# A change to a kernel

A Trainium2 kernel in raw Bass. Each change is traced through the code before it is run; then its result is given, and at the end why.

## The kernel

This version passes the check below. Parts that the changes do not touch are left out, as marked.

~~~python
from contextlib import ExitStack
import concourse.bass as bass
from concourse import mybir
F32 = mybir.dt.float32
F32R = mybir.dt.float32r
U8 = mybir.dt.uint8
U32 = mybir.dt.uint32
ALU = mybir.AluOpType
ACT = mybir.ActivationFunctionType
AX = mybir.AxisListType
P = 128
BATCH, SEQ, C = 16, 256, 128
T = BATCH * SEQ
TILES = T // P
CT = 4
CH = CT * P
NCH = T // CH
HB = 4
LN_EPS = 1e-5
LIN_EPS = 1e-15
NE = 8
NH = 16
D = C // NH
# ... lines 24 to 26 left out
BT = SEQ // P
# ... lines 28 to 30 left out
def stats_vector(v, nc, b, s, layer):
    done = s["stats"]
    n = 0
    mean, diff, var, sd, r, t = (b.ln[:, k, :] for k in range(6))
# ... lines 35 to 41 left out
    nc.vector.tensor_tensor(diff, diff, diff, ALU.mult).then_inc(done, 1)
    nc.vector.tensor_scalar(var, var, 1.0 / C, LN_EPS, ALU.mult, ALU.add).then_inc(done, 1)
    v.wait_ge(done, 6)
    nc.vector.scalar_tensor_tensor(var, diff, 0.25, var, ALU.mult, ALU.add).then_inc(s["var"], 1)
    v.wait_ge(s["sd"], 1)
    nc.vector.reciprocal(r, sd).then_inc(done, 1)
    v.wait_ge(done, 7)
    nc.vector.tensor_tensor(t, r, r, ALU.mult).then_inc(done, 1)
    v.wait_ge(done, 8)
    nc.vector.tensor_tensor(t, t, var, ALU.mult).then_inc(done, 1)
    v.wait_ge(done, 9)
    nc.vector.tensor_scalar(t, t, -0.5, 1.5, ALU.mult, ALU.add).then_inc(done, 1)
    v.wait_ge(done, 10)
    nc.vector.tensor_tensor(r, r, t, ALU.mult).then_inc(done, 1)
# ... lines 56 to 59 left out
def normalise(nc, b, out, tile):
    return nc.vector.tensor_scalar(out, b.x[:, tile, :], b.ln[:, 0, tile], b.ln[:, 4, tile],
                                   ALU.subtract, ALU.mult)
# ... lines 63 to 65 left out
FFN_XT, FFN_Y, FFN_YT = 4, 5, 6
def ffn_tensor(pe, nc, b, s):
    bank = b.banks
    def turn_x(c):
        pe.wait_ge(s["xn_ready"], c + 1)
        if not (isinstance(c, int) and c == 0):
            pe.wait_ge(s["x_split"], c)
        for j in range(CT):
            mm = pe.transpose(bank[:, FFN_XT, P * j:P * j + P], b.xn[:, j, :], b.ident[:, :])
        mm.then_inc(s["xt_full"], 1)
    def first(c):
        pe.wait_ge(s["x_split"], c + 1)
# ... lines 78 to 83 left out
    def middle(c, m):
        for k in range(HB):
# ... lines 86 to 89 left out
            mm = pe.matmul(bank[:, m, :], w, b.h_lo[:, k, :], start=False, stop=k == HB - 1)
        mm.then_inc(s["z_full"], 1)
    def last(c):
        pe.wait_ge(s["y_copied"], c + 1)
        for k in range(HB):
            pe.wait_ge(s["z_split"], 8 * c + 5 + k)
            pe.matmul(bank[:, FFN_Y, :], b.k2[:, k, :], b.g_hi[:, k, :], start=k == 0, stop=False)
            mm = pe.matmul(bank[:, FFN_Y, :], b.k2[:, k, :], b.g_lo[:, k, :], start=False, stop=k == HB - 1)
        mm.then_inc(s["y_full"], 1)
    def turn_y(c):
        pe.wait_ge(s["y_copied"], c + 2)
        pe.wait_ge(s["x_added"], c + 1)
        for j in range(CT):
            mm = pe.transpose(bank[:, FFN_YT, P * j:P * j + P], b.y[:, P * j:P * j + P], b.ident[:, :])
        mm.then_inc(s["yt_full"], 1)
# ... lines 105 to 125 left out
def ffn_scalar(act, nc, b, s):
    bank = b.banks
    stats_scalar(act, nc, b, s)
    act.sem_inc(s["y_copied"], 1)
    def x_hi(c):
        act.wait_ge(s["xt_full"], c + 1)
        nc.scalar.copy(b.xh[:, :], bank[:, FFN_XT, :]).then_inc(s["x_hi"], 1)
# ... lines 133 to 135 left out
    def y_copy(c):
        act.wait_ge(s["y_full"], c + 1)
# ... lines 138 to 158 left out
def ffn_vector(v, nc, b, s, layer):
    bank = b.banks
    stats_vector(v, nc, b, s, layer)
    v.sem_inc(s["x_added"], 1)
    def xn(c):
        if not (isinstance(c, int) and c == 0):
            v.wait_ge(s["xt_full"], c)
        for j in range(CT):
            ins = normalise(nc, b, b.xn[:, j, :], bass.ds(c * CT + j, 1))
        ins.then_inc(s["xn_ready"], 1)
    def x_lo(c):
        v.wait_ge(s["x_hi"], c + 1)
        nc.vector.tensor_tensor(b.xl[:, :], bank[:, FFN_XT, :], b.xh[:, :].bitcast(F32),
                                ALU.subtract).then_inc(s["x_split"], 1)
    def relu_lo(n, m, hi, lo):
        v.wait_ge(s["z_hi"], n + 1)
        nc.vector.scalar_tensor_tensor(lo[:, m, :], bank[:, m, :], 0.0, hi[:, m, :].bitcast(F32),
                                       ALU.max, ALU.subtract).then_inc(s["z_split"], 1)
    def add(c):
        v.wait_ge(s["yt_full"], c + 1)
        xs = b.xc[:, bass.ds(c, 1), :]
        nc.vector.tensor_tensor(xs, xs, bank[:, FFN_YT:FFN_YT + 1, :], ALU.add).then_inc(s["x_added"], 1)
        v.wait_ge(s["x_added"], c + 2)
        for j in range(CT):
            nc.vector.bn_stats(b.bn[:, bass.ds(c * CT + j, 1), :], b.x[:, bass.ds(c * CT + j, 1), :]).then_inc(b.bn_done, 1)
# ... lines 184 to 201 left out
            relu_lo(8 * i + 16 + m, m, b.h_hi, b.h_lo)
    relu_lo(8 * NCH - 4, 0, b.g_hi, b.g_lo)
    add(NCH - 2)
    for m in range(1, HB):
# ... lines 206 to 221 stand in the diff
                t = 2 * half + j
# ... lines 223 to 229 stand in the diff
                t = 2 * e + j
# ... lines 231 to 252 stand in the diff
    with act.Fori(0, NCH) as c:
        act.wait_ge(s["xt_full"], c + 1)
        nc.scalar.copy(b.xT[:, :], bank[:, LIN_XT, :]).then_inc(s["xt_ready"], 1)
        for half in range(2):
            act.wait_ge(s["kv_full"], 2 * c + half + 1)
            nc.scalar.activation(b.kv[:, 2 * half:2 * half + 2, 0:256],
                                 bank[:, LIN_KV + half, :].rearrange("p (t f) -> p t f", t=2),
# ... lines 260 to 310 stand in the diff
        sp.dma_start(b.w1_raw[:, :], b.W1[bass.ds(e, 1), :, :].rearrange("o c h -> (o c) h")).then_inc(s["weights_in"], 16)
        sp.dma_start(b.w2_raw[:, :, :],
                     b.W2[bass.ds(e, 1), :, :].rearrange("o (k p) c -> p (o k) c", p=P)).then_inc(s["weights_in"], 16)
def moe_gpsimd(pool, nc, b, s):
    w2 = b.w2_raw[:, :, :].rearrange("p k c -> p (k c)")
    def split(e, half, part):
        raw, w_hi, w_lo = ((b.w1_raw[:, :], b.w1h[:, half, :], b.w1l[:, half, :]) if part % 2 == 0 else
                           (w2, b.w2h[:, half, :], b.w2l[:, half, :]))
        if part < 2:
            nc.gpsimd.tensor_copy(w_hi, raw).then_inc(s["weights_hi"], 1)
        else:
            pool.wait_ge(s["weights_hi"], 2 * e + part - 1)
            nc.gpsimd.tensor_tensor(w_lo, raw, w_hi.bitcast(F32), ALU.subtract).then_inc(s["weights_split"], 1)
    def hi(n):
        pool.wait_ge(s["z_gelu"], HB * n + HI_GPSIMD + 1 + HB)
        pool.wait_ge(s["h_used"], HB * n + HI_GPSIMD + 1)
        pool.sem_inc(s["passed"], 1)
        nc.gpsimd.tensor_copy(b.h_hi[:, HI_GPSIMD, :], b.h_raw[:, HI_GPSIMD, :]).then_inc(s["hi_gpsimd"], 1)
    def expert(e, half):
        hi(NCH * e)
        pool.wait_ge(s["weights_in"], 32 * (e + 1) + 32)
        pool.wait_ge(s["h_used"], HB * NCH * e + HB)
        pool.sem_inc(s["passed"], 1)
# ... lines 334 to 338 left out
    pool.sem_inc(s["weights_split"], 2)
    pool.wait_ge(s["weights_in"], 32)
# ... lines 341 to 343 left out
    with pool.Fori(0, NE // 2 - 1) as pair:
        expert(2 * pair + 1, 1)
        expert(2 * pair + 2, 0)
    with pool.Fori(0, NCH) as c:
        hi(NCH * (NE - 1) + c)
def moe_tensor(pe, nc, b, s):
    bank = b.banks
# ... lines 351 to 368 stand in the diff
        xh, xl = b.xh_all[:, bass.ds(c * CH, CH)], b.xl_all[:, bass.ds(c * CH, CH)]
        pe.matmul(bank[:, m, :], wh, xh, start=True, stop=False)
        pe.matmul(bank[:, m, :], wl, xh, start=False, stop=False)
        pe.matmul(bank[:, m, :], wh, xl, start=False, stop=True).then_inc(s["z_full"], 1)
    def second(n, parity, m, half):
        y = bank[:, MOE_Y[parity], :]
# ... lines 375 to 381 left out
    def turn_y(n, parity):
        pe.wait_ge(s["y_copied"], n + 1 + 2)
        pe.wait_ge(s["x_added"], n + 1)
        for j in range(CT):
            mm = pe.transpose(bank[:, MOE_YT[parity], P * j:P * j + P], b.y[:, P * j:P * j + P], b.ident[:, :])
        mm.then_inc(s["yt_full"], 1)
    def step(e, c, parity, half, edge=None):
# ... lines 389 to 391 left out
        for m in range(HB):
# ... lines 393 to 396 left out
            second(n, parity, m, half)
            if m == 1 and edge != "start":
                turn_y(n - 1, 1 - parity)
    def expert(e, half, start=False, last=False):
        step(e, 0, 0, half, "start" if start else None)
        step(e, 1, 1, half)
        with pe.Fori(1, NCH // 2 - 1) as i:
            step(e, 2 * i, 0, half)
# ... lines 405 to 411 stand in the diff
    expert(0, 0, start=True)
    with pe.Fori(0, NE // 2 - 1) as pair:
        expert(2 * pair + 1, 1)
        expert(2 * pair + 2, 0)
    expert(NE - 1, 1, last=True)
    turn_y(NE * NCH - 1, 1)
def moe_scalar(act, nc, b, s):
    bank = b.banks
# ... lines 420 to 432 stand in the diff
        act.sem_inc(s["passed"], 1)
        nc.scalar.activation(b.h_raw[:, m, :], bank[:, m, :], ACT.Gelu,
                             bias=b.b1[:, bass.ds(4 * e + m, 1)]).then_inc(s["z_gelu"], 1)
    def hi(n, m):
        act.wait_ge(s["z_gelu"], HB * n + m + 1 + HB)
        act.wait_ge(s["h_used"], HB * n + m + 1)
        act.sem_inc(s["passed"], 1)
        nc.scalar.copy(b.h_hi[:, m, :], b.h_raw[:, m, :]).then_inc(s["hi_scalar"], 1)
# ... lines 441 to 447 left out
    def y_copy(n, e, parity):
        act.wait_ge(s["h_used"], HB * n + HB + HB)
        act.wait_ge(s["yt_full"], n + 1)
        act.sem_inc(s["passed"], 1)
        nc.scalar.activation(b.y[:, :], bank[:, MOE_Y[parity], :], ACT.Identity,
                             bias=b.b2[:, bass.ds(e, 1)]).then_inc(s["y_copied"], 1)
    def expert(e, last=False):
        with act.Fori(0, NCH // 2 - 1) as i:
            for parity in range(2):
                n = NCH * e + 2 * i + parity
                blocks(n + 1, e)
                y_copy(n, e, parity)
        blocks(NCH * e + NCH - 1, e)
        y_copy(NCH * e + NCH - 2, e, 0)
        if not last:
            blocks(NCH * e + NCH, e + 1)
        y_copy(NCH * e + NCH - 1, e, 1)
    blocks(0, 0)
# ... lines 466 to 486 stand in the diff
                                b.br[:, None, :].to_broadcast([P, CT, NE]), ALU.add).then_inc(s["lg_ready"], 1)
        v.wait_ge(s["lg_ready"], c + 2)
        v.sem_inc(s["passed"], 1)
# ... lines 490 to 528 stand in the diff
        elif m == HI_VECTOR:
            v.wait_ge(s["hi_vector"], n + 1)
        else:
            v.wait_ge(s["hi_gpsimd"], n + 1)
        nc.vector.tensor_tensor(b.h_lo[:, m, :], b.h_raw[:, m, :], b.h_hi[:, m, :].bitcast(F32),
                                ALU.subtract).then_inc(s["h_split"], 1)
    def hi(n):
        v.wait_ge(s["z_gelu"], HB * n + HI_VECTOR + 1 + HB)
        v.wait_ge(s["h_used"], HB * n + HI_VECTOR + 1)
        v.sem_inc(s["passed"], 1)
        nc.vector.tensor_copy(b.h_hi[:, HI_VECTOR, :], b.h_raw[:, HI_VECTOR, :]).then_inc(s["hi_vector"], 1)
    def add(n, e, c, parity):
        v.wait_ge(s["yt_full"], n + 2)
        v.wait_ge(s["x_added"], n + 2)
        for j in range(CT):
            xs = b.x[:, bass.ds(c * CT + j, 1), :]
            ins = nc.vector.scalar_tensor_tensor(xs, bank[:, MOE_YT[parity]:MOE_YT[parity] + 1, P * j:P * j + P],
# ... lines 546 to 551 stand in the diff
        if e is not None:
            add(n - 1, e, c, parity)
        hi(n + 1)
        lo(n + 1, 2)
        lo(n + 1, 3)
    def expert(e, previous):
# ... lines 558 to 560 left out
        with v.Fori(0, NCH // 2 - 1) as i:
            step(n + 2 * i + 2, e, 2 * i + 1, 1)
            step(n + 2 * i + 3, e, 2 * i + 2, 0)
    lo(0, 0)
    lo(0, 1)
# ... lines 566 to 571 stand in the diff
    n = NCH * (NE - 1)
    step(n, NE - 2, NCH - 1, 1)
    step(n + 1, NE - 1, 0, 0)
    with v.Fori(0, NCH // 2 - 2) as i:
        step(n + 2 * i + 2, NE - 1, 2 * i + 1, 1)
        step(n + 2 * i + 3, NE - 1, 2 * i + 2, 0)
# ... lines 578 to 586 stand in the diff
S_BANK, ST_BANK, PV_BANK = 0, 2, 6
QK = 96
S_SLOTS, ST_SLOTS, PV_SLOTS = 2, 2, 2
P_SLOTS = 6
def maxima(kind, g):
    return [("max", kind, g, h, t) for h in range(4 if kind in ("rec", "rnext") else 2) for t in range(BT)]
def step_order(own, mid, rec, prep, fin):
    kinds = (["own"] if own else []) + (["rec"] if rec else [])
# ... lines 595 to 661 left out
    before, last = pairs[-2], pairs[-1]
# ... lines 663 to 688 left out
    def add(self, key, k=1):
        self.n[key] = self.n.get(key, 0) + k
# ... lines 691 to 721 left out
STAGES = ("own", "mid", "rec", "fin", "prep")
def walk(k, stages, body, e=0):
    own, mid, rec, fin, prep = (name in stages for name in STAGES)
    k.own, k.mid, k.rec, k.fin, k.prep = own, mid, rec, fin, prep
# ... lines 726 to 730 left out
        k.add(name, int(name in stages))
# ... lines 732 to 737 left out
    before = dict(k.n)
# ... lines 739 to 756 left out
def att_tensor(pe, nc, b, s):
    bank = b.banks
# ... lines 759 to 765 left out
    def body(what, kind, g, u, t, e):
# ... lines 767 to 791 left out
        elif what == "turn":
            pe.wait_ge(s["shift_cols"], k.mark["shift_" + kind] + 1)
            cols = b.m_rec if kind in ("rec", "rnext") else b.m_own
            for j in range(BT):
                mm = pe.transpose(bank[:, st, tiles[j]], cols[:, j, 32 * g:32 * g + P].bitcast(F32), b.ident[:, :])
# ... lines 797 to 800 left out
        elif what == "unit":
# ... lines 802 to 805 left out
            for n in range(4):
# ... lines 807 to 812 left out
                mm = pe.matmul(bank[:, st + n // 2, SEQ * (n % 2):SEQ * (n % 2) + SEQ], lhs, rhs,
# ... lines 814 to 816 left out
        elif what == "pv":
# ... lines 818 to 822 left out
            for j in range(4):
# ... lines 824 to 826 left out
                mm = pe.matmul(bank[32 * j:32 * j + 32, pv_bank, 0:SEQ], val, b.p[:, first + j // 2, at:at + SEQ],
# ... lines 828 to 830 left out
        elif what == "flip":
            pe.wait_ge(s["pv_saved"], k.at("flip") + 1)
            for j in range(BT):
                mm = pe.transpose(bank[:, pv_bank, SEQ + P * j:SEQ + P * j + P],
# ... lines 835 to 839 left out
        elif what == "past":
            for n in range(PAST * BT):
                out = bank[:, st, P * n:P * n + P]
                pe.matmul(out, b.pastT[:, P * n:P * n + P], b.wrv[:, :], start=True, stop=False)
                mm = pe.matmul(out, b.ones[0:1, 0:P], b.brv[0:1, :], start=False, stop=True)
# ... lines 845 to 854 left out
        elif what == "prep" and kind == "x":
            pe.wait_ge(s["xn_ready"], k.at("prep") + 1)
            for j in range(BT):
                mm = pe.transpose(bank[:, st, tiles[j]], b.xn[:, j, :], b.ident[:, :])
            mm.then_inc(s["st_full"], 1)
            k.mark["xT"] = k.at("st")
        elif what == "prep" and kind == "v":
            for j in range(BT):
                mm = pe.matmul(bank[:, st, tiles[j]], b.xT[:, tiles[j]], b.wv[:, :], start=True, stop=True)
            mm.then_inc(s["st_full"], 1)
        elif what == "own" and kind == "ctx":
            pe.wait_ge(s["normed"], k.mark["flip_own"] + 1 + PV_SLOTS)
            for j in range(BT):
                mm = pe.transpose(bank[:, st, tiles[j]], b.ctx[:, j, :], b.ident[:, :])
# ... lines 869 to 873 left out
        elif what == "fin" and kind == "ctx":
            pe.wait_ge(s["normed"], k.mark["flip_start"] + PV_SLOTS)
            for j in range(BT):
                mm = pe.transpose(bank[:, st, tiles[j]], b.rctx[:, j, :], b.ident[:, :])
# ... lines 878 to 889 left out
def att_scalar(act, nc, b, s):
    bank = b.banks
# ... lines 892 to 944 left out
    nc.scalar.copy(b.k_own[QK:P, :, :], b.sel[QK:P, 0:NH, None].to_broadcast([32, NH, SEQ])).then_inc(s["sel_ready"], 1)
# ... lines 946 to 948 left out
def att_gpsimd(pool, nc, b, s):
    pool.wait_ge(b.loaded["att"], 16 * b.n_loads["att"])
    k = Counts()
    def body(what, kind, g, u, t, e):
        if what == "keep":
            if k.fin:
                pool.wait_ge(s["mix"], 3 * k.at("fin") + 3)
            if k.rec:
                pool.wait_ge(s["kept"], k.at("mid"))
                pool.sem_inc(s["passed"], 1)
                nc.gpsimd.tensor_copy(b.out_older[:, :], b.out_kept[:, :]).then_inc(s["kept_older"], 1)
                pool.wait_ge(s["kept_older"], k.at("rec") + 1)
            if k.mid:
                pool.wait_ge(s["st_free"], k.mark["out"] + 1 + ST_SLOTS)
                pool.sem_inc(s["passed"], 1)
# ... lines 964 to 966 left out
        elif kind == "k":
            pool.wait_ge(s["s_free"], k.at("s") + 1 + S_SLOTS)
            pool.sem_inc(s["passed"], 1)
            for h in range(4):
                out = b.k_rec[0:QK, 4 * g + h, :] if what == "past" else b.k_own[0:QK, 4 * g + h, :]
                width = PAST * SEQ if what == "past" else SEQ
                ins = nc.gpsimd.tensor_scalar(out, b.k_parts[0:QK, g, 0:width].bitcast(F32), b.headmask[0:QK, h:h + 1],
                                              1.0, ALU.mult, ALU.mult)
            ins.then_inc(s["masked"], 1)
    run_prologue(k, body)
    run_steps(pool, k, body)
def att_vector(v, nc, b, s, layer):
    bank = b.banks
    stats_vector(v, nc, b, s, layer)
    v.sem_inc(s["s_free"], S_SLOTS)
    v.sem_inc(s["normed"], PV_SLOTS)
    v.wait_ge(b.loaded["att"], 16 * b.n_loads["att"])
    nc.vector.tensor_copy(b.k_rec[QK:P, :, :].rearrange("p h (a n) -> p (h a) n", a=PAST),
                          b.sel[QK:P, NH:NH + NH * PAST, None].to_broadcast([32, NH * PAST, SEQ])).then_inc(s["sel_ready"], 1)
    nc.vector.tensor_scalar(b.bg[:, :], b.bg[:, :], 0.5, None, ALU.mult).then_inc(s["half_bg"], 1)
    k = Counts()
    def xn(entry):
        for j in range(BT):
            ins = normalise(nc, b, b.xn[:, j, :], bass.ds(entry * BT + j, 1))
        ins.then_inc(s["xn_ready"], 1)
    xn(0)
    def body(what, kind, g, u, t, e):
# ... lines 994 to 1000 left out
        elif what == "shift":
# ... lines 1002 to 1007 left out
            nc.vector.tensor_tensor(lo, mx[:, :, :], hi.bitcast(F32), ALU.subtract).then_inc(s["shift_cols"], 1)
        elif what == "norm":
            xn(e + 1)
        elif kind in ("k", "q", "rq"):
# ... lines 1012 to 1017 left out
            nc.vector.scalar_tensor_tensor(part, src[rows, 0:width], bias[rows, g:g + 1], part.bitcast(F32),
                                           ALU.add, ALU.subtract).then_inc(s["s_free"], 1)
        elif what == "flip":
# ... lines 1021 to 1024 left out
            inv = b.inv[:, slot, :, :]
            nc.vector.reciprocal(inv[:, :, :, None], acc[:, :, :, D:D + 1]).then_inc(s["inv"], 1)
            v.wait_ge(s["inv"], n + 1)
            ctx = b.ctx if kind == "own" else b.rctx
            out = ctx[:, :, 32 * g:32 * g + 32].rearrange("p j (h d) -> p j h d", d=D)
            inv = inv[:, :, :, None].to_broadcast([P, BT, 4, D])
            if kind == "own" or u == 0:
                nc.vector.tensor_tensor(out, acc[:, :, :, 0:D], inv, ALU.mult).then_inc(s["normed"], 1)
            else:
                nc.vector.tensor_tensor(b.rec_tmp[:, :, :, :], acc[:, :, :, 0:D], inv, ALU.mult).then_inc(s["scaled"], 1)
# ... lines 1035 to 1038 left out
        elif what == "fin" and kind == "gate":
# ... lines 1040 to 1042 left out
            nc.vector.tensor_tensor(b.mixd[:, :], b.rcT[:, :], b.out_older[:, :], ALU.subtract).then_inc(s["mix"], 1)
            v.wait_ge(s["mix"], n + 1)
            v.wait_ge(s["st_free"], k.at("st") + 1 + ST_SLOTS)
            nc.vector.scalar_tensor_tensor(b.mixd[:, :], b.th[:, :], 1.0, b.mixd[:, :],
                                           ALU.add, ALU.mult).then_inc(s["mix"], 1)
            v.wait_ge(s["mix"], n + 2)
            nc.vector.scalar_tensor_tensor(b.mixd[:, :], b.mixd[:, :], 0.5, b.out_older[:, :],
                                           ALU.mult, ALU.add).then_inc(s["mix"], 1)
        elif what == "fin" and kind == "mix":
            v.wait_ge(s["s_full"], k.at("s") + 1)
            tile = (e - 3) * BT + g
            xs = b.x[:, bass.ds(tile, 1), :]
            nc.vector.tensor_tensor(xs, xs, src[:, None, 0:P], ALU.add).then_inc(s["s_free"], 1)
            v.wait_ge(s["s_free"], k.at("s") + 1 + S_SLOTS)
            nc.vector.bn_stats(b.bn[:, bass.ds(tile, 1), :], xs).then_inc(b.bn_done, 1)
    run_prologue(k, body)
    run_steps(v, k, body)
def macaron(nc, a, out):
    with ExitStack() as ctx:
        def sb(name, shape, dt=F32):
            return ctx.enter_context(nc.sbuf_tensor(name, shape, dt))
        def sems(prefix, names):
            return {n: ctx.enter_context(nc.semaphore(f"{prefix}_{n}")) for n in names}
# ... lines 1066 to 1071 left out
        b.xn = sb("xn", [P, CT, C])
        b.xT = sb("xT", [P, CH])
        b.bn = sb("bn", [P, TILES, 6])
        b.ln = sb("ln", [P, 6, TILES])
        b.ident = sb("ident", [P, P])
        b.ones = sb("ones", [1, P])
# ... lines 1078 to 1082 left out
        b.xh_all, b.xl_all = wide[:, 0:T], wide[:, T:2 * T]
# ... lines 1084 to 1086 left out
        b.xl = sb("xl", [P, CH], F32R)
        b.k0u = sb("k0u", [P, 2, 512], U8)
        b.k1u = sb("k1u", [P, HB, 512], U8)
        b.k2u = sb("k2u", [P, HB, C], U8)
        b.k0f = b.y
        b.k0 = sb("k0", [P, 512], F32R)
        b.k1 = sb("k1", [P, HB, 512], F32R)
        b.k2 = sb("k2", [P, HB, C], F32R)
        b.sc = sb("sc", [P, 16])
        b.ffn_scale = b.sc[:, 15:16]
# ... lines 1097 to 1103 stand in the diff
        b.kv = work[:, 0:3 * CH].rearrange("p (t n) -> p t n", t=CT)
        b.kvm = work[:, 3 * CH:4 * CH].rearrange("p (e n) -> p e n", e=2)
        b.rec, b.ratio, b.qT = (work[:, n * CH:(n + 1) * CH] for n in (4, 5, 6))
        b.wr = sb("wr", [P, NE])
        b.br = sb("br", [P, NE])
        b.b1 = sb("b1", [P, NE * HB])
        b.b2 = sb("b2", [P, NE])
        b.iota8 = sb("iota8", [P, NE])
        b.w1_raw = sb("w1_raw", [P, 512])
        b.w2_raw = sb("w2_raw", [P, HB, C])
        b.w1h, b.w1l, b.w2h, b.w2l = (sb(n, [P, 2, 512], F32R) for n in ("w1h", "w1l", "w2h", "w2l"))
# ... lines 1115 to 1123 stand in the diff
        b.bq, b.bk, b.brq, b.brk = (sb(n, [QK, NG]) for n in ("bq", "bk", "brq", "brk"))
        b.wv, b.wrv, b.wo = (sb(n, [P, C]) for n in ("wv", "wrv", "wo"))
        b.wg = sb("wg", [P, 2, C])
        b.brv = sb("brv", [1, C])
        b.bv, b.bo, b.bg = (sb(n, [P, 1]) for n in ("bv", "bo", "bg"))
# ... lines 1129 to 1140 left out
        b.inv = sb("inv", [P, 2, BT, 4])
        b.rec_tmp = sb("rec_tmp", [P, BT, 4, D])
        b.ctx, b.rctx = sb("ctx", [P, BT, C]), sb("rctx", [P, BT, C])
        b.outT = sb("outT", [P, SEQ])
        b.out_kept, b.out_older = b.wkv0[:, :], b.blockmask[:, :]
        b.th, b.mixd, b.ctxT = b.y[:, 0:SEQ], b.y[:, SEQ:2 * SEQ], b.xT[:, SEQ:2 * SEQ]
        b.rcT = b.xn[:, BT:2 * BT, :].rearrange("p j f -> p (j f)")
        loads = {
            "ffn": [(b.k0u[:, :, :], a["L0_ffn_k0"].rearrange("(h p) n -> p h n", p=P)),
                    (b.k1u[:, :, :], a["L0_ffn_k1"].rearrange("(k p) n -> p k n", p=P)),
# ... lines 1151 to 1157 stand in the diff
            "att": [(b.wq[:, :, :], a["wq_rep"]), (b.wk[:, :, :], a["wk_rep"]), (b.wrq[:, :, :], a["wrq_rep"]),
                    (b.wrk[:, :, :], a["wrk_rep"]), (b.bq[:, :], a["bq_rep"]), (b.bk[:, :], a["bk_rep"]),
                    (b.brq[:, :], a["brq_rep"]), (b.brk[:, :], a["brk_rep"]),
                    (b.wv[:, :], a["L1_attn_Wv"]), (b.wrv[:, :], a["L1_attn_Wrv"]), (b.wo[:, :], a["L1_attn_Wo"]),
# ... lines 1162 to 1165 left out
                   + [(dst[:, :], a[n].rearrange("(p o) -> p o", o=1)) for dst, n in
                      ((b.bv, "L1_attn_bv"), (b.bo, "L1_attn_bo"), (b.bg, "L1_attn_bg"))],
        }
        b.n_loads = {name: len(group) for name, group in loads.items()}
        b.loaded = sems("loaded", loads)
        b.W1, b.W2 = a["L1_ffn_W1"], a["L1_ffn_W2"]
        x_in = [ctx.enter_context(nc.semaphore(f"x_in{c}")) for c in range(NCH)]
        b.bn_done = ctx.enter_context(nc.semaphore("bn_done"))
        x_out = ctx.enter_context(nc.semaphore("x_out"))
        setup = sems("setup", ["signs", "abs", "diff", "weights", "fills"])
        layer_sems = [sems("ffn_a", FFN_SEMS), sems("lin", LIN_SEMS), sems("ffn_b", FFN_SEMS),
                      sems("moe_a", MOE_SEMS), sems("att", ATT_SEMS), sems("moe_b", MOE_SEMS)]
        ffn_a, lin, ffn_b, moe_a, att, moe_b = layer_sems
        block = ctx.enter_context(nc.Block())
        x_dram = a["L0_attn_x"].rearrange("e (j p) f -> p (e j) f", p=P)
        out_dram = out.rearrange("e (j p) f -> p (e j) f", p=P)
        @block.sync
        def _(sp):
            for c in range(NCH):
                sp.dma_start(b.x[:, CT * c:CT * c + CT, :], x_dram[:, CT * c:CT * c + CT, :]).then_inc(x_in[c], 16)
            for name in ("lin", "moe", "att"):
                for dst, src in loads[name]:
                    sp.dma_start(dst, src).then_inc(b.loaded[name], 16)
# ... lines 1189 to 1196 stand in the diff
        def _(act):
            for dst, src in loads["ffn"]:
                act.dma_start(dst, src).then_inc(b.loaded["ffn"], 16)
            ffn_scalar(act, nc, b, ffn_a)
            lin_scalar(act, nc, b, lin)
            ffn_scalar(act, nc, b, ffn_b)
            act.wait_ge(b.loaded["moe"], 16 * b.n_loads["moe"])
            moe_scalar(act, nc, b, moe_a)
            act.wait_ge(b.loaded["att"], 16 * b.n_loads["att"])
            att_scalar(act, nc, b, att)
            moe_scalar(act, nc, b, moe_b)
        @block.gpsimd
        def _(pool):
            nc.gpsimd.memset(b.ones[:, :], 1.0).then_inc(setup["fills"], 1)
            nc.gpsimd.memset(b.kv[:, :, 2 * C:3 * C], 1.0).then_inc(setup["fills"], 1)
            nc.gpsimd.memset(b.v_own[:, :, :, D:D + 1], 1.0).then_inc(setup["fills"], 1)
            nc.gpsimd.memset(b.v_rec[:, :, :, D:D + 1], 1.0).then_inc(setup["fills"], 1)
            nc.gpsimd.memset(b.v_own[:, :, :, D + 1:VW], 0.0).then_inc(setup["fills"], 1)
# ... lines 1215 to 1220 stand in the diff
            moe_gpsimd(pool, nc, b, moe_b)
        @block.tensor
        def _(pe):
            pe.wait_ge(b.loaded["ffn"], 16 * b.n_loads["ffn"])
            pe.wait_ge(setup["weights"], 3)
            ffn_tensor(pe, nc, b, ffn_a)
            pe.wait_ge(b.loaded["lin"], 16 * b.n_loads["lin"])
            pe.wait_ge(setup["fills"], 8)
            lin_tensor(pe, nc, b, lin)
            ffn_tensor(pe, nc, b, ffn_b)
            pe.wait_ge(b.loaded["moe"], 16 * b.n_loads["moe"])
# ... lines 1232 to 1235 left out
        def _(v):
            v.wait_ge(b.loaded["ffn"], 16 * b.n_loads["ffn"])
# ... lines 1238 to 1242 left out
            nc.vector.tensor_tensor(sign, pos, neg, ALU.subtract).then_inc(setup["signs"], 1)
            v.wait_ge(setup["signs"], 3)
            nc.vector.tensor_scalar(twice, sign, 2.0, None, ALU.mult).then_inc(setup["signs"], 1)
            nc.vector.tensor_scalar(minus, sign, -1.0, None, ALU.mult).then_inc(setup["signs"], 1)
            nc.vector.tensor_tensor(b.sc[:, 13:15], s01, sign, ALU.mult).then_inc(setup["abs"], 1)
            nc.vector.tensor_tensor(b.k0f[:, :], b.k0u[:, 0, :], b.k0u[:, 1, :], ALU.subtract).then_inc(setup["diff"], 1)
            v.wait_ge(setup["signs"], 5)
            v.wait_ge(setup["abs"], 1)
            nc.vector.scalar_tensor_tensor(b.sc[:, 13:14], b.sc[:, 13:14], 2.0, b.sc[:, 14:15],
                                           ALU.mult, ALU.mult).then_inc(setup["abs"], 1)
            v.wait_ge(setup["abs"], 2)
            nc.vector.tensor_tensor(b.ffn_scale, b.sc[:, 13:14], b.sc[:, 2:3], ALU.mult).then_inc(setup["abs"], 1)
            v.wait_ge(setup["diff"], 1)
            nc.vector.tensor_scalar(b.k0[:, :], b.k0f[:, :], twice[:, 0:1], None, ALU.mult).then_inc(setup["weights"], 1)
            nc.vector.tensor_scalar(b.k1[:, :, :], b.k1u[:, :, :], twice[:, 1:2], minus[:, 1:2],
                                    ALU.mult, ALU.add).then_inc(setup["weights"], 1)
            nc.vector.tensor_scalar(b.k2[:, :, :], b.k2u[:, :, :], 2.0, -1.0, ALU.mult, ALU.add).then_inc(setup["weights"], 1)
            v.wait_ge(setup["abs"], 3)
            for c in range(NCH):
                v.wait_ge(x_in[c], 16)
                for t in range(CT * c, CT * c + CT):
                    nc.vector.bn_stats(b.bn[:, t, :], b.x[:, t, :]).then_inc(b.bn_done, 1)
            ffn_vector(v, nc, b, ffn_a, 0)
            v.wait_ge(b.loaded["lin"], 16 * b.n_loads["lin"])
# ... lines 1267 to 1276 stand in the diff
    from concourse.bass_utils import run_bass_kernel_spmd
    def grouped(w):
        w = np.asarray(w).reshape(C, NG, 32)
        return np.concatenate([w, w, w], axis=2)
    def grouped_bias(v):
        v = np.asarray(v).reshape(NG, 32).T
# ... lines 1283 to 1294 stand in the diff
    arrays["past_t"] = given["L1_attn_past_states"].reshape(PAST * SEQ, C).T
    for name, w, bias in (("q", "Wq", "bq"), ("k", "Wk", "bk"), ("rq", "Wrq", "brq"), ("rk", "Wrk", "brk")):
        arrays[f"w{name}_rep"] = grouped(given["L1_attn_" + w])
        arrays[f"b{name}_rep"] = grouped_bias(given["L1_attn_" + bias])
    f = np.arange(P)
    arrays["ident"] = np.eye(P, dtype=np.float32)
    mask = (f[:, None] // 4 == f[None, :] // 4).astype(np.float32)
    arrays["blockmask"] = np.concatenate([mask, mask], axis=1)
    arrays["iota8"] = np.tile(np.arange(NE, dtype=np.float32), (P, 1))
# ... lines 1304 to 1322 left out
~~~

## The check

Each version is built for the chip and then run in the instruction-level simulator with its race detector on. The run must end, and the outputs must be finite and agree with the reference within bounds. A version can fail by a data race, a semaphore race, a deadlock, NaN or inf, wrong values, a read of memory that it has not written, or a refusal by the build. The simulator fills memory that was never written with NaN and refuses most reads of bytes that still belong to an earlier tile.

## Change 1, to the kernel above

~~~diff
--- before.py
+++ after.py
@@ -206,16 +206,19 @@
         relu_lo(8 * NCH - 4 + m, m, b.g_hi, b.g_lo)
     add(NCH - 1)
 LIN_SEMS = STATS_SEMS + ["xn_ready", "xt_full", "xt_ready", "q_full", "q_ready", "kv_full", "kv_ready",
-                         "sum_full", "sum_ready", "ratio_full", "den", "inv", "ratio_ready", "y_full", "x_added"]
+                         "sum_full", "sum_ready", "ratio_full", "den", "inv", "ratio_ready", "y_full", "biased",
+                         "x_added"]
 LIN_XT, LIN_Q, LIN_KV, LIN_SUM, LIN_NUM = 0, 1, 2, 4, 6
 def lin_tensor(pe, nc, b, s):
     bank = b.banks
-    with pe.Fori(0, NCH) as c:
+    def turn_x(c):
         pe.wait_ge(s["xn_ready"], c + 1)
-        pe.wait_ge(s["x_added"], c + 1)
+        if not (isinstance(c, int) and c == 0):
+            pe.wait_ge(s["x_added"], c)
         for j in range(CT):
             mm = pe.transpose(bank[:, LIN_XT, P * j:P * j + P], b.xn[:, j, :], b.ident[:, :])
         mm.then_inc(s["xt_full"], 1)
+    def keys_values(c):
         pe.wait_ge(s["xt_ready"], c + 1)
         for half in range(2):
             for j in range(2):
@@ -223,7 +226,9 @@
                 mm = pe.matmul(bank[:, LIN_KV + half, 256 * j:256 * j + 256], b.xT[:, P * t:P * t + P],
                                b.wkv0[:, :], start=True, stop=True)
             mm.then_inc(s["kv_full"], 1)
+    def queries():
         pe.matmul(bank[:, LIN_Q, :], b.wq0[:, :], b.xT[:, :], start=True, stop=True).then_inc(s["q_full"], 1)
+    def sums(c):
         for e in range(2):
             pe.wait_ge(s["kv_ready"], 2 * c + e + 1)
             for j in range(2):
@@ -231,22 +236,39 @@
                 mm = pe.matmul(bank[:, LIN_SUM + e, 0:256], b.kv[:, t, 0:P], b.kv[:, t, P:3 * P],
                                start=j == 0, stop=j == 1)
             mm.then_inc(s["sum_full"], 1)
+    def attend(c):
         pe.wait_ge(s["q_ready"], c + 1)
         for e in range(2):
             pe.wait_ge(s["sum_ready"], 2 * c + e + 1)
             rhs = b.qT[:, SEQ * e:SEQ * e + SEQ]
             pe.matmul(bank[:, LIN_NUM + e, SEQ:2 * SEQ], b.kvm[:, e, P:2 * P], rhs, start=True, stop=True)
-            pe.matmul(bank[:, LIN_NUM + e, 0:SEQ], b.kvm[:, e, 0:P], rhs,
-                      start=True, stop=True).then_inc(s["ratio_full"], 1)
-        for e in range(2):
-            pe.wait_ge(s["ratio_ready"], 2 * c + e + 1)
-            for j in range(2):
-                t = 2 * e + j
-                pe.matmul(bank[:, LIN_XT, P * t:P * t + P], b.ratio[:, P * t:P * t + P], b.wp0[:, :],
-                          start=True, stop=False)
-                mm = pe.matmul(bank[:, LIN_XT, P * t:P * t + P], b.ones[0:1, 0:P], b.pb0[0:1, :],
-                               start=False, stop=True)
+            mm = pe.matmul(bank[:, LIN_NUM + e, 0:SEQ], b.kvm[:, e, 0:P], rhs, start=True, stop=True)
+        mm.then_inc(s["ratio_full"], 1)
+    def project(c):
+        pe.wait_ge(s["ratio_ready"], c + 1)
+        for t in range(CT):
+            mm = pe.matmul(bank[:, LIN_XT, P * t:P * t + P], b.ratio[:, P * t:P * t + P], b.wp0[:, :],
+                           start=True, stop=True)
         mm.then_inc(s["y_full"], 1)
+    turn_x(0)
+    keys_values(0)
+    queries()
+    turn_x(1)
+    sums(0)
+    keys_values(1)
+    attend(0)
+    queries()
+    with pe.Fori(1, NCH - 1) as c:
+        turn_x(c + 1)
+        sums(c)
+        keys_values(c + 1)
+        project(c - 1)
+        attend(c)
+        queries()
+    sums(NCH - 1)
+    project(NCH - 2)
+    attend(NCH - 1)
+    project(NCH - 1)
 def lin_scalar(act, nc, b, s):
     bank = b.banks
     stats_scalar(act, nc, b, s)
@@ -260,51 +282,65 @@
                                  ACT.Relu).then_inc(s["kv_ready"], 1)
         act.wait_ge(s["q_full"], c + 1)
         nc.scalar.activation(b.qT[:, :], bank[:, LIN_Q, :], ACT.Relu).then_inc(s["q_ready"], 1)
+def lin_gpsimd(pool, nc, b, s):
+    with pool.Fori(0, NCH) as c:
+        pool.wait_ge(s["xn_ready"], c + 1)
+        pool.sem_inc(s["passed"], 1)
+        xs = b.x[:, bass.ds(c * CT, CT), :]
+        nc.gpsimd.tensor_tensor(xs, xs, b.pb0[:, None, :].to_broadcast([P, CT, C]), ALU.add).then_inc(s["biased"], 1)
 def lin_vector(v, nc, b, s, layer):
     bank = b.banks
     stats_vector(v, nc, b, s, layer)
-    v.sem_inc(s["x_added"], 1)
-    for j in range(CT):
-        ins = normalise(nc, b, b.xn[:, j, :], bass.ds(j, 1))
-    ins.then_inc(s["xn_ready"], 1)
-    def attend(c):
+    v.sem_inc(s["x_added"], 2)
+    def xn(c):
+        if not (isinstance(c, int) and c == 0):
+            v.wait_ge(s["xt_full"], c)
+        for j in range(CT):
+            ins = normalise(nc, b, b.xn[:, j, :], bass.ds(c * CT + j, 1))
+        ins.then_inc(s["xn_ready"], 1)
+    def mask(c):
         for e in range(2):
             v.wait_ge(s["sum_full"], 2 * c + e + 1)
             nc.vector.tensor_tensor(b.kvm[:, e, :], bank[:, LIN_SUM + e, 0:256], b.blockmask[:, :],
                                     ALU.mult).then_inc(s["sum_ready"], 1)
-        for e in range(2):
-            v.wait_ge(s["ratio_full"], 2 * c + e + 1)
-            sl = slice(SEQ * e, SEQ * e + SEQ)
-            nc.vector.tensor_scalar(b.rec[:, sl], bank[:, LIN_NUM + e, SEQ:2 * SEQ], LIN_EPS, None, ALU.add).then_inc(s["den"], 1)
-            v.wait_ge(s["den"], 2 * c + e + 1)
-            nc.vector.reciprocal(b.rec[:, sl], b.rec[:, sl]).then_inc(s["inv"], 1)
-            v.wait_ge(s["inv"], 2 * c + e + 1)
-            nc.vector.tensor_tensor(b.ratio[:, sl], bank[:, LIN_NUM + e, 0:SEQ], b.rec[:, sl],
-                                    ALU.mult).then_inc(s["ratio_ready"], 1)
+    def divide(c):
+        v.wait_ge(s["ratio_full"], c + 1)
+        rec, ratio = (t.rearrange("p (e n) -> p e n", e=2) for t in (b.rec, b.ratio))
+        nc.vector.tensor_scalar(rec, bank[:, LIN_NUM:LIN_NUM + 2, SEQ:2 * SEQ], LIN_EPS, None, ALU.add).then_inc(s["den"], 1)
+        v.wait_ge(s["den"], c + 1)
+        nc.vector.reciprocal(rec, rec).then_inc(s["inv"], 1)
+        v.wait_ge(s["inv"], c + 1)
+        nc.vector.tensor_tensor(ratio, bank[:, LIN_NUM:LIN_NUM + 2, 0:SEQ], rec, ALU.mult).then_inc(s["ratio_ready"], 1)
     def add(c):
         v.wait_ge(s["y_full"], c + 1)
+        v.wait_ge(s["biased"], c + 1)
         xs = b.xc[:, bass.ds(c, 1), :]
         nc.vector.tensor_tensor(xs, xs, bank[:, LIN_XT:LIN_XT + 1, :], ALU.add).then_inc(s["x_added"], 1)
-        v.wait_ge(s["x_added"], c + 2)
+        v.wait_ge(s["x_added"], c + 3)
         for j in range(CT):
             nc.vector.bn_stats(b.bn[:, bass.ds(c * CT + j, 1), :], b.x[:, bass.ds(c * CT + j, 1), :]).then_inc(b.bn_done, 1)
-    with v.Fori(0, NCH - 1) as c:
-        v.wait_ge(s["xt_full"], c + 1)
-        for j in range(CT):
-            ins = normalise(nc, b, b.xn[:, j, :], bass.ds((c + 1) * CT + j, 1))
-        ins.then_inc(s["xn_ready"], 1)
-        attend(c)
-        add(c)
-    attend(NCH - 1)
+    xn(0)
+    xn(1)
+    mask(0)
+    divide(0)
+    xn(2)
+    with v.Fori(1, NCH - 2) as c:
+        mask(c)
+        add(c - 1)
+        divide(c)
+        xn(c + 2)
+    for c in (NCH - 2, NCH - 1):
+        mask(c)
+        add(c - 1)
+        divide(c)
     add(NCH - 1)
 MOE_SEMS = STATS_SEMS + ["xn_ready", "xt_full", "xt_ready", "x_hi", "x_split", "lg_full", "lg_ready", "rt",
-                         "rt_diff", "rt_exp", "rt_top", "rt_idx", "rt_w2", "w_ready", "weights_in", "weights_hi",
+                         "rt_diff", "rt_exp", "rt_top", "rt_idx", "rt_place", "weights_in", "weights_hi",
                          "weights_split", "z_full", "z_gelu", "hi_scalar", "hi_vector", "hi_gpsimd", "h_split",
                          "h_used", "y_copied", "yt_full", "x_added"]
-MOE_XT, MOE_LG = 6, 7
+MOE_XT, MOE_LG = (6, 5), 7
 MOE_Y, MOE_YT = (4, 6), (5, 7)
 HI_SCALAR, HI_VECTOR, HI_GPSIMD = (0, 1), 2, 3
-RT_STEPS = 8
 def moe_sync(sp, nc, b, s):
     with sp.Fori(0, NE) as e:
         sp.wait_ge(s["weights_split"], 2 * e + 2)
@@ -351,18 +387,27 @@
     pe.sem_inc(s["h_used"], HB)
     pe.sem_inc(s["lg_full"], 1)
     pe.sem_inc(s["yt_full"], 1)
-    with pe.Fori(0, NCH) as c:
+    def turn_x(c, parity):
         pe.wait_ge(s["xn_ready"], c + 1)
         pe.wait_ge(s["x_split"], c + 1)
         for j in range(CT):
-            mm = pe.transpose(bank[:, MOE_XT, P * j:P * j + P], b.xn[:, j, :], b.ident[:, :])
+            mm = pe.transpose(bank[:, MOE_XT[parity], P * j:P * j + P], b.xn[:, j, :], b.ident[:, :])
         mm.then_inc(s["xt_full"], 1)
+    def logits(c):
         pe.wait_ge(s["xt_ready"], c + 1)
         pe.wait_ge(s["lg_ready"], c + 1)
         for j in range(CT):
             mm = pe.matmul(bank[:, MOE_LG, NE * j:NE * j + NE], b.xT[:, P * j:P * j + P], b.wr[:, :],
                            start=True, stop=True)
         mm.then_inc(s["lg_full"], 1)
+    turn_x(0, 0)
+    with pe.Fori(0, NCH // 2 - 1) as i:
+        for parity in range(2):
+            turn_x(2 * i + parity + 1, 1 - parity)
+            logits(2 * i + parity)
+    turn_x(NCH - 1, 1)
+    logits(NCH - 2)
+    logits(NCH - 1)
     def first(n, c, m, half):
         pe.wait_ge(s["z_gelu"], HB * n + m + 1)
         wh, wl = b.w1h[:, half, P * m:P * m + P], b.w1l[:, half, P * m:P * m + P]
@@ -405,7 +450,7 @@
             step(e, 2 * i + 1, 1, half)
         step(e, NCH - 2, 0, half)
         step(e, NCH - 1, 1, half, "last" if last else "next expert")
-    pe.wait_ge(s["x_split"], NCH + 1)
+    pe.wait_ge(s["x_split"], NCH + 2)
     pe.wait_ge(s["weights_split"], 4)
     for m in range(HB):
         first(0, 0, m, 0)
@@ -420,13 +465,15 @@
     stats_scalar(act, nc, b, s)
     act.sem_inc(s["z_gelu"], HB)
     act.sem_inc(s["y_copied"], 2)
-    with act.Fori(0, NCH) as c:
-        act.wait_ge(s["xt_full"], c + 1)
-        act.wait_ge(s["lg_full"], c + 1)
-        nc.scalar.copy(b.xT[:, :], bank[:, MOE_XT, :]).then_inc(s["xt_ready"], 1)
-        nc.scalar.copy(b.xh_all[:, bass.ds(c * CH, CH)], bank[:, MOE_XT, :]).then_inc(s["x_hi"], 1)
-        act.wait_ge(s["rt_diff"], c + 1)
-        nc.scalar.activation(b.rt[:, 1, :], b.rt[:, 0, :], ACT.Exp).then_inc(s["rt_exp"], 1)
+    with act.Fori(0, NCH // 2) as i:
+        for parity in range(2):
+            c = 2 * i + parity
+            act.wait_ge(s["xt_full"], c + 1)
+            act.wait_ge(s["lg_full"], c + 1)
+            nc.scalar.copy(b.xT[:, :], bank[:, MOE_XT[parity], :]).then_inc(s["xt_ready"], 1)
+            nc.scalar.copy(b.xh_all[:, bass.ds(c * CH, CH)], bank[:, MOE_XT[parity], :]).then_inc(s["x_hi"], 1)
+    act.wait_ge(s["rt_diff"], NCH)
+    nc.scalar.activation(b.rt[:, 1, :], b.rt[:, 0, :], ACT.Exp).then_inc(s["rt_exp"], 1)
     def gelu(n, e, m):
         act.wait_ge(s["z_full"], HB * n + m + 1)
         act.wait_ge(s["h_split"], HB * n + m + 1)
@@ -466,21 +513,22 @@
     with act.Fori(0, NE - 1) as e:
         expert(e)
     expert(NE - 1, last=True)
-def moe_vector(v, nc, b, s, layer):
+def moe_vector(v, nc, b, s, layer, stats):
     bank = b.banks
     stats_vector(v, nc, b, s, layer)
     v.sem_inc(s["h_split"], HB)
     v.sem_inc(s["x_added"], 2)
-    for name in ("x_split", "lg_ready"):
-        v.sem_inc(s[name], 1)
-    for j in range(CT):
-        ins = normalise(nc, b, b.xn[:, j, :], bass.ds(j, 1))
-    ins.then_inc(s["xn_ready"], 1)
-    steps = s["rt"]
-    diff, ex, w1, w2 = (b.rt[:, k, :] for k in range(4))
-    def route(c):
+    v.sem_inc(s["x_split"], 2)
+    v.sem_inc(s["lg_ready"], 1)
+    def xn(c):
+        if not (isinstance(c, int) and c == 0):
+            v.wait_ge(s["xt_full"], c)
+        for j in range(CT):
+            ins = normalise(nc, b, b.xn[:, j, :], bass.ds(c * CT + j, 1))
+        ins.then_inc(s["xn_ready"], 1)
+    def choose(c, parity):
         v.wait_ge(s["x_hi"], c + 1)
-        nc.vector.tensor_tensor(b.xl_all[:, bass.ds(c * CH, CH)], bank[:, MOE_XT, :],
+        nc.vector.tensor_tensor(b.xl_all[:, bass.ds(c * CH, CH)], bank[:, MOE_XT[parity], :],
                                 b.xh_all[:, bass.ds(c * CH, CH)].bitcast(F32), ALU.subtract).then_inc(s["x_split"], 1)
         v.wait_ge(s["lg_full"], c + 2)
         nc.vector.tensor_tensor(b.lg[:, :, :], bank[:, MOE_LG, 0:CT * NE].rearrange("p (j e) -> p j e", e=NE),
@@ -490,39 +538,45 @@
         for j in range(CT):
             nc.vector.max(b.top[:, j, :], b.lg[:, j, :]).then_inc(s["rt_top"], 1)
         v.wait_ge(s["rt_top"], CT * c + CT)
-        nc.vector.tensor_tensor(diff, b.top[:, :, 1], b.top[:, :, 0], ALU.subtract).then_inc(s["rt_diff"], 1)
+        nc.vector.tensor_tensor(b.rt[:, 0, bass.ds(c * CT, CT)], b.top[:, :, 1], b.top[:, :, 0],
+                                ALU.subtract).then_inc(s["rt_diff"], 1)
         for j in range(CT):
             nc.vector.max_index(b.idx[:, j, :], b.top[:, j, :], b.lg[:, j, :]).then_inc(s["rt_idx"], 1)
         v.wait_ge(s["rt_idx"], CT * c + CT)
-        nc.vector.tensor_copy(b.idxf[:, :, :], b.idx[:, :, 0:2]).then_inc(steps, 1)
-        v.wait_ge(s["rt_exp"], c + 1)
+        nc.vector.tensor_copy(b.idxf[:, bass.ds(c * CT, CT), :], b.idx[:, :, 0:2]).then_inc(s["rt_place"], 1)
+    def weigh():
+        steps = s["rt"]
+        ex, w1, w2 = (b.rt[:, k, :] for k in range(1, 4))
+        all_experts = [P, TILES, NE]
+        iota = b.iota8[:, None, :].to_broadcast(all_experts)
+        v.wait_ge(s["rt_place"], NCH)
+        for k in range(2):
+            nc.vector.tensor_tensor(b.oh[:, k, :, :], iota, b.idxf[:, :, k:k + 1].to_broadcast(all_experts),
+                                    ALU.is_equal).then_inc(steps, 1)
+        v.wait_ge(s["rt_exp"], 1)
         nc.vector.tensor_scalar(w1, ex, 1.0, None, ALU.add).then_inc(steps, 1)
-        v.wait_ge(steps, RT_STEPS * c + 2)
+        v.wait_ge(steps, 3)
         nc.vector.reciprocal(w1, w1).then_inc(steps, 1)
-        iota = b.iota8[:, None, :].to_broadcast([P, CT, NE])
-        for k in range(2):
-            nc.vector.tensor_tensor(b.oh[:, k, :, :], iota, b.idxf[:, :, k:k + 1].to_broadcast([P, CT, NE]),
-                                    ALU.is_equal).then_inc(steps, 1)
-        v.wait_ge(steps, RT_STEPS * c + 3)
+        v.wait_ge(steps, 4)
         nc.vector.tensor_scalar(w1, w1, 0.5, None, ALU.mult).then_inc(steps, 1)
-        v.wait_ge(steps, RT_STEPS * c + 6)
+        v.wait_ge(steps, 5)
         nc.vector.tensor_tensor(w2, w1, ex, ALU.mult).then_inc(steps, 1)
-        nc.vector.tensor_tensor(b.oh[:, 0, :, :], b.oh[:, 0, :, :], w1[:, :, None].to_broadcast([P, CT, NE]),
+        nc.vector.tensor_tensor(b.oh[:, 0, :, :], b.oh[:, 0, :, :], w1[:, :, None].to_broadcast(all_experts),
                                 ALU.mult).then_inc(steps, 1)
-        v.wait_ge(steps, RT_STEPS * c + 8)
-        nc.vector.tensor_tensor(b.oh[:, 1, :, :], b.oh[:, 1, :, :], w2[:, :, None].to_broadcast([P, CT, NE]),
-                                ALU.mult).then_inc(s["rt_w2"], 1)
-        v.wait_ge(s["rt_w2"], c + 1)
-        nc.vector.tensor_tensor(b.wf[:, bass.ds(c * CT, CT), :], b.oh[:, 0, :, :], b.oh[:, 1, :, :],
-                                ALU.add).then_inc(s["w_ready"], 1)
-    with v.Fori(0, NCH - 1) as c:
-        v.wait_ge(s["xt_full"], c + 1)
-        for j in range(CT):
-            ins = normalise(nc, b, b.xn[:, j, :], bass.ds((c + 1) * CT + j, 1))
-        ins.then_inc(s["xn_ready"], 1)
-        route(c)
-    route(NCH - 1)
-    v.wait_ge(s["w_ready"], NCH)
+        v.wait_ge(steps, 7)
+        nc.vector.tensor_tensor(b.oh[:, 1, :, :], b.oh[:, 1, :, :], w2[:, :, None].to_broadcast(all_experts),
+                                ALU.mult).then_inc(steps, 1)
+        v.wait_ge(steps, 8)
+        nc.vector.tensor_tensor(b.wf[:, :, :], b.oh[:, 0, :, :], b.oh[:, 1, :, :], ALU.add).then_inc(steps, 1)
+        v.wait_ge(steps, 9)
+    xn(0)
+    xn(1)
+    with v.Fori(0, NCH // 2 - 1) as i:
+        for parity in range(2):
+            choose(2 * i + parity, parity)
+            xn(2 * i + parity + 2)
+    choose(NCH - 2, 0)
+    choose(NCH - 1, 1)
     def lo(n, m):
         if m in HI_SCALAR:
             v.wait_ge(s["hi_scalar"], 2 * n + m + 1)
@@ -546,6 +600,11 @@
                                                  b.wfe[:, bass.ds(c * CT * NE + j * NE + e, 1)], xs,
                                                  ALU.mult, ALU.add)
         ins.then_inc(s["x_added"], 1)
+        if stats and isinstance(e, int) and e == NE - 1:
+            v.wait_ge(s["x_added"], n + 3)
+            for j in range(CT):
+                nc.vector.bn_stats(b.bn[:, bass.ds(c * CT + j, 1), :],
+                                   b.x[:, bass.ds(c * CT + j, 1), :]).then_inc(b.bn_done, 1)
     def step(n, e, c, parity):
         lo(n + 1, 0)
         lo(n + 1, 1)
@@ -566,6 +625,7 @@
     hi(0)
     lo(0, 2)
     lo(0, 3)
+    weigh()
     expert(0, None)
     with v.Fori(0, NE - 2) as e:
         expert(e + 1, e)
@@ -578,9 +638,6 @@
     step(n + NCH - 2, NE - 1, NCH - 3, 1)
     add(NE * NCH - 2, NE - 1, NCH - 2, 0)
     add(NE * NCH - 1, NE - 1, NCH - 1, 1)
-    v.wait_ge(s["x_added"], NE * NCH + 2)
-    with v.Fori(0, TILES) as t:
-        nc.vector.bn_stats(b.bn[:, bass.ds(t, 1), :], b.x[:, bass.ds(t, 1), :]).then_inc(b.bn_done, 1)
 ATT_SEMS = STATS_SEMS + ["xn_ready", "sel_ready", "s_full", "s_hi", "s_free", "st_full", "st_free", "masked",
                          "shift_hi", "shift_cols", "pv_done", "pv_saved", "flipped", "inv", "scaled", "normed",
                          "half_bg", "kept", "kept_older", "mix"]
@@ -1097,7 +1154,7 @@
         b.wq0 = sb("wq0", [P, C])
         b.wkv0 = sb("wkv0", [P, 2 * C])
         b.wp0 = sb("wp0", [P, C])
-        b.pb0 = sb("pb0", [1, C])
+        b.pb0 = sb("pb0", [P, C])
         b.blockmask = sb("blockmask", [P, 2 * C])
         work = sb("work", [P, P_SLOTS * 4 * SEQ])
         b.h_raw = work[:, P_SLOTS * 4 * SEQ - HB * CH:].rearrange("p (k n) -> p k n", n=CH)
@@ -1115,9 +1172,9 @@
         b.lg = sb("lg", [P, CT, NE])
         b.top = sb("top", [P, CT, 8])
         b.idx = sb("idx", [P, CT, 8], U32)
-        b.idxf = sb("idxf", [P, CT, 2])
-        b.rt = sb("rt", [P, 4, CT])
-        b.oh = sb("oh", [P, 2, CT, NE])
+        b.idxf = sb("idxf", [P, TILES, 2])
+        b.rt = sb("rt", [P, 4, TILES])
+        b.oh = work[:, 0:2 * TILES * NE].rearrange("p (k t e) -> p k t e", k=2, e=NE)
         b.wfe = sb("wfe", [P, TILES * NE])
         b.wf = b.wfe[:, :].rearrange("p (t e) -> p t e", e=NE)
         b.wq, b.wk, b.wrq, b.wrk = (sb(n, [P, NG, QK]) for n in ("wq", "wk", "wrq", "wrk"))
@@ -1151,7 +1208,7 @@
                     (b.k2u[:, :, :], a["L0_ffn_k2"].rearrange("(k p) n -> p k n", p=P)),
                     (b.sc[:, 0:3], a["s_cols"]), (b.ident[:, :], a["ident"])],
             "lin": [(b.wq0[:, :], a["wqkv0_t"][:, 0:C]), (b.wkv0[:, :], a["wqkv0_t"][:, C:3 * C]),
-                    (b.wp0[:, :], a["wproj0_t"]), (b.pb0[:, :], a["L0_attn_proj_bias"].rearrange("(o f) -> o f", o=1)),
+                    (b.wp0[:, :], a["wproj0_t"]), (b.pb0[:, :], a["pb_rows"]),
                     (b.blockmask[:, :], a["blockmask"])],
             "moe": [(b.wr[:, :], a["L1_ffn_Wr"]), (b.br[:, :], a["br_rows"]),
                     (b.b1[:, :], a["b1_t"]), (b.b2[:, :], a["b2_t"]), (b.iota8[:, :], a["iota8"])],
@@ -1189,8 +1246,8 @@
             moe_sync(sp, nc, b, moe_a)
             sp.wait_ge(moe_a["weights_split"], 2 * NE + 2)
             moe_sync(sp, nc, b, moe_b)
-            sp.wait_ge(moe_b["x_added"], NE * NCH + 2)
             for c in range(NCH):
+                sp.wait_ge(moe_b["x_added"], NCH * (NE - 1) + c + 1 + 2)
                 sp.dma_start(out_dram[:, CT * c:CT * c + CT, :], b.x[:, CT * c:CT * c + CT, :]).then_inc(x_out, 16)
             sp.wait_ge(x_out, 16 * NCH)
         @block.scalar
@@ -1215,6 +1272,8 @@
             nc.gpsimd.memset(b.v_rec[:, :, :, D + 1:VW], 0.0).then_inc(setup["fills"], 1)
             nc.gpsimd.memset(b.m_own[:, :, :].bitcast(F32), 0.0).then_inc(setup["fills"], 1)
             nc.gpsimd.memset(b.m_rec[:, :, :].bitcast(F32), 0.0).then_inc(setup["fills"], 1)
+            pool.wait_ge(b.loaded["lin"], 16 * b.n_loads["lin"])
+            lin_gpsimd(pool, nc, b, lin)
             moe_gpsimd(pool, nc, b, moe_a)
             att_gpsimd(pool, nc, b, att)
             pool.wait_ge(moe_b["var"], 1)
@@ -1267,10 +1326,10 @@
             lin_vector(v, nc, b, lin, 1)
             ffn_vector(v, nc, b, ffn_b, 2)
             v.wait_ge(b.loaded["moe"], 16 * b.n_loads["moe"])
-            moe_vector(v, nc, b, moe_a, 3)
+            moe_vector(v, nc, b, moe_a, 3, stats=True)
             v.wait_ge(setup["fills"], 8)
             att_vector(v, nc, b, att, 4)
-            moe_vector(v, nc, b, moe_b, 5)
+            moe_vector(v, nc, b, moe_b, 5, stats=False)
 def kernel(**inputs):
     import numpy as np
     import concourse.bacc as bacc
@@ -1283,12 +1342,13 @@
         return np.concatenate([v, v, v], axis=0)
     given = {n: np.asarray(v) for n, v in inputs.items()}
     arrays = {n: given[n] for n in (
-        "L0_attn_x", "L0_attn_proj_bias", "L0_ffn_k0", "L0_ffn_k1", "L0_ffn_k2", "L1_attn_Wv", "L1_attn_bv",
+        "L0_attn_x", "L0_ffn_k0", "L0_ffn_k1", "L0_ffn_k2", "L1_attn_Wv", "L1_attn_bv",
         "L1_attn_Wo", "L1_attn_bo", "L1_attn_Wrv", "L1_attn_brv", "L1_attn_Wg", "L1_attn_bg", "L1_ffn_Wr",
         "L1_ffn_W1", "L1_ffn_W2")}
     arrays["wqkv0_t"] = given["L0_attn_qkv_weight"].T
     arrays["wproj0_t"] = given["L0_attn_proj_weight"].T
     arrays["s_cols"] = np.tile(np.stack([given["L0_ffn_s0"], given["L0_ffn_s1"], given["L0_ffn_s2"]]).reshape(1, 3), (P, 1))
+    arrays["pb_rows"] = np.tile(given["L0_attn_proj_bias"], (P, 1))
     arrays["br_rows"] = np.tile(given["L1_ffn_br"], (P, 1))
     arrays["b1_t"] = given["L1_ffn_b1"].reshape(NE * HB, P).T
     arrays["b2_t"] = given["L1_ffn_b2"].T
~~~

### Trace

1. The diff, hunk by hunk.
- Lin sems: `biased` added.
- `lin_tensor`: split into `turn_x`, `keys_values`, `queries`, `sums`, `attend` and `project`, and software-pipelined over banks 0 to 7.
- `lin_gpsimd`: new; adds `pb0` into `b.x`.
- `lin_vector`: reordered; `x_added` starts at 2; `divide` covers both NUM banks.
- Moe sems: `rt_place` in; `rt_w2` and `w_ready` out. `MOE_XT = (6, 5)`.
- `moe_tensor`, `moe_scalar`: routing loops by parity; one Exp over 32 tiles.
- `moe_vector`: `choose` per chunk, `weigh` once, bn_stats moved into `add`.
- Buffers: `pb0` [P,C]; `idxf` and `rt` widened; `oh` placed in `work[:, 0:512]`.
- Sync: output DMA per chunk. Host: `pb_rows`.

2. Lin trips, with NCH = 8. PE: turn 0, kv 0, q 0, turn 1, sums 0, kv 1, attend 0, q 1. The loop c = 1..6 does turn c+1, sums c, kv c+1, project c-1, attend c, q c+1. The tail is sums 7, project 6, attend 7, project 7. Vector: xn 0, xn 1, mask 0, divide 0, xn 2. Its loop c = 1..5 does mask c, add c-1, divide c, xn c+2, followed by c = 6, 7 without xn, then add 7. Every chunk appears once in each.

3. Can bank 0 be overwritten early? `turn_x` and `project` share it. `project(c-1)` follows `keys_values(c+1)`, which waits `xt_ready` c+2, so the scalar copy is over. `turn_x(c+1)` follows `project(c-2)` and needs add(c-2), whose increment makes `x_added` 2+(c-1) = c+1. The wait is `x_added >= c+1`. At c=1 it is 2, the initial value; at c=2 it is 3, add(0); at c=6 it is 7, add(4). `project(7)` after `project(6)` has no `x_added` wait, but it waits `ratio_ready` 8, from divide(7), which vector issues after add(6) has waited for its own `x_added` 9. Ordered.

4. The other lin banks.
- Q, bank 1: q c+1 follows attend c, which waits `q_ready` c+1.
- KV, banks 2 and 3: kv c+1 follows sums c, which waits `kv_ready` 2c+2.
- SUM, banks 4 and 5: sums c follows attend c-1, which waits `sum_ready` 2c.
- NUM, banks 6 and 7: attend c follows project c-1, which waits `ratio_ready` c, the last reader of NUM.
All close, including c = 1 and c = 7.

5. Lin SBUF reuse.
- `xT` is rewritten after `xt_full` c+2, and turn c+1 comes after q c on PE; the Trainium skill states that matmuls start and complete in program order.
- `qT` is rewritten after q c+1, behind attend c.
- `kv` is rewritten after kv c+1, behind sums c.
- `kvm`: mask c waits sums c, behind attend c-1.
- `ratio` and `rec`: divide c waits `ratio_full` c+1, from attend c, behind project c-1, which waited for divide c-1.
- `xn`: xn(c) waits `xt_full` c.
Inside `divide`, each read after write has a wait: `den` c+1, then `inv` c+1.

6. Does lin deadlock? xn(2) waits `xt_full` 2, from turn 1, which needs `xn_ready` 2 and `x_added` 1; both exist. Add(0) needs `y_full` 1 from project 0, which needs `xt_ready` 3 through kv 2. Turn 2 needs `xn_ready` 3, issued before the vector loop. In trip c, turn c+1 needs xn(c+1), made in the previous vector trip. Scalar takes q c before copying xT c+1, and PE issues q c before turn c+1. No cycle.

7. Does the gpsimd bias collide with vector on `b.x`? The pool waits `xn_ready` c+1, so the normalise reads of chunk c are done; `add(c)` waits `biased` c+1 before its read-modify-write. The statistics finished before xn(0). `pb0` is [P,C], filled from `pb_rows` of 128 identical rows, and the pool waits `loaded["lin"]`. All operands are SBUF, legal for GpSimd. Each chunk gets the bias once, since the ones-row matmul was removed. The pool fills precede this code, so PE's `fills` 8 is not held back.

8. `divide` views banks 6:8, columns 256:512, as [P,2,256] against `rec` [P,2,256]. Each instruction has at most one PSUM tensor input, within the skill's PSUM rule. `project` writes four disjoint regions, each start and stop in a single matmul, so clearing the bits destroys no sum.

9. Moe routing on PE: turn 0; i = 0..2 gives turns 1..6 and logits 0..5; then turn 7, logits 6, logits 7. Parity of turn 1 is 1, of turn 2 is 0: matches c mod 2. Turn c reuses the bank of c-2 and needs choose(c-2): `x_split` 2+(c-1) = c+1, exactly its wait. The scalar reads precede through `x_hi`. `xT` waits `lg_full` c+1, and LG waits `lg_ready` c+1. Vector's choose(1) needs logits 1, behind turn 2, which needs xn(2), issued after choose(0). No cycle. The final PE wait, NCH+2 = 10, covers choose(7), so bank 5 is free before YT use.

10. Were the removed per-chunk waits protecting `top` and `idx`? The next `max` overwrites `top` after the diff read it; the next `max_index` overwrites `idx` after the tensor_copy. The next `choose` waits `lg_ready` for a vector instruction issued later than both reads. The skill calls VectorE's queue strict FIFO, and with the DRAIN a later completion follows the earlier ones. The diff is also ahead of the awaited `rt_idx`. Closed.

11. `weigh` counts: two one-hots and the add make 3; reciprocal 4; half 5; w2 6; oh0 7; oh1 8; wf 9. Waits 3, 4, 5, 7, 8 and 9 match the operands, w2 at 6 being covered by 7. Exp waits `rt_diff` 8, so all 32 columns exist; `rt_place` 8 covers `idxf`. Scalar waits for nothing that sits after `weigh`. Adds come only afterwards.

12. Does `oh` in `work[:, 0:512]` overlap live data? `h_raw` starts at 6144-2048 = 4096. `kv` shares columns 0 to 1535 but is dead after lin; lin is not run again, so losing its ones is harmless. Attention's use of `work` is declared in lines left out; moe_b's `weigh` comes after `xt_full` from PE and after scalar's stats, both behind attention. In moe_a, `weigh` ends before attention's `sd` exchange.

13. Moved bn_stats: chunks with e = NE-1 as a Python int are c=0; 1..4 in the loop; 5; 6; 7. That is 32 tiles. The wait n+3 equals 2+(n+1). The NE-2 add is excluded. The final moe_b output waits 56+c+3 = n+3, and nothing later writes that chunk.

14. Space: `pb0` stays 512 bytes per partition, `idxf` +224, `rt` +448, `oh` -256: +416 bytes. The total cannot be formed from the printed lines. Semaphores: +1 in lin, -1 in each moe set.

15. No fault was found. The riskiest access is the interleaved use of bank 0 by `turn_x` and `project`, closed by `wait_ge(s["x_added"], c)` and, at the end, by `ratio_ready` following add. What remains is the layout in unprinted lines. The forecast is a pass.

Verdict before the run: it passes the check (chance of passing: 88 in 100).

### Result

The version passed the check.

## Why change 1 passed

A near version deadlocked:

~~~text
DeadlockException: Deadlock detected!
simulate(): machine quiescent with 15 timeline(s) still parked — deadlock:
  Core 0: DVE waits for PE, PE waits for DVE.
  The program has branches, so an instruction said to be still to come may never run.
  Core 0: DVE is stuck at I-9993 (TensorTensor, kernel.py:303): lin_sum_full (Sem145) is 2 and must be >= 3. PE I-3478 (Matmult, kernel.py:235) would add 1, but comes 6 instructions after I-3468, where PE is stuck; 3 more instructions would add to it.
[cut]
~~~

From that version to this one:

~~~diff
--- before.py
+++ after.py
@@ -214,5 +214,6 @@
     def turn_x(c):
         pe.wait_ge(s["xn_ready"], c + 1)
-        pe.wait_ge(s["x_added"], c + 1)
+        if not (isinstance(c, int) and c == 0):
+            pe.wait_ge(s["x_added"], c)
         for j in range(CT):
             mm = pe.transpose(bank[:, LIN_XT, P * j:P * j + P], b.xn[:, j, :], b.ident[:, :])
~~~

The easiest place to break is bank 0, which `turn_x` and `project` share. `turn_x(c + 1)` stands ahead of `sums(c)` on PE, while Vector runs `mask(c)` before `add(c - 1)`. So the turn may wait only for an add that Vector has already passed. With `v.sem_inc(s["x_added"], 2)`, the line `pe.wait_ge(s["x_added"], c)` gives turn 2 a bound of 2, met from the start, and turn 3 a bound of 3, met by `add(0)`. That is enough: turn 3 overwrites what `project(0)` wrote and `add(0)` read, and `project(1)` comes after turn 3.

The near version waited for `c + 1`. Its turn 2 needs 3, hence `add(0)`. Vector reaches `add(0)` only after `mask(1)`, whose first wait is `sum_full` 3. Only `sums(1)`, behind turn 2 on PE, can supply it. The message says exactly this: `lin_sum_full` is 2 and must be at least 3, and the Matmult that would raise it comes 6 instructions after PE's stuck one. The printed part of the message does not name PE's wait; the only wait that differs between the two versions makes it the `x_added` wait. The rule comes from the code: each queue stops at an unmet wait, and these two would wait on each other.

On a chip. No chip run of this version is shown, and a pass in the simulator leaves that open.

The trace in hindsight. The forecast was right. Step 3 decided it, with bounds 2 at c=1, 3 at c=2 and 7 at c=6; step 6 ordered the remaining lin waits. One false step: 11, "Scalar waits for nothing that sits after `weigh`". `gelu` with n=2, m=0 waits `h_split` 9, while the initial 4 and the four `lo(0, ...)` give 8; the ninth is `lo(1, 0)`, after `weigh`. No cycle follows, because the Exp that `weigh` needs is issued before every `gelu`. Step 12 rested partly on left-out lines for attention's use of `work`. The pass settles for the checker the doubt over that layout and over space.

To carry over. When a loop is software-pipelined and a buffer is shared by an early and a late stage, recount each reuse wait against the primed value. Then check that the increment it needs does not sit, on the other engine, behind a wait that only later work on this engine can meet.
